# A change to a kernel

A Trainium2 kernel in Tile. Each change is traced through the code before it is run; then its result is given, and at the end why.

## The inputs

From the reference program:

~~~python
kernel_name = 'mk_macaron_d2_jaxref_r8_5292e3'
~~~

The reference program's inputs, by name, type and shape:

~~~text
L0_attn_x: float32 [2, 512, 512]
L0_attn_norm_w: float32 [512]
L0_attn_in_proj_w: float32 [18560, 512]
L0_attn_conv_w: float32 [10240, 4]
L0_attn_conv_b: float32 [10240]
L0_attn_dt_bias: float32 [128]
L0_attn_A_log: float32 [128]
L0_attn_Dp: float32 [128]
L0_attn_gnorm_w: float32 [8192]
L0_attn_out_proj_w: float32 [512, 8192]
L0_ffn_w1: int32 [5504, 64]
L0_ffn_s1: float32 [11008]
L0_ffn_w2: int32 [5504, 64]
L0_ffn_s2: float32 [11008]
L0_ffn_w3: int32 [5504, 64]
L0_ffn_s3: float32 [11008]
L1_attn_Wq: float32 [512, 512]
L1_attn_Wk: float32 [128, 512]
L1_attn_Wv: float32 [128, 512]
L1_attn_Wo: float32 [512, 512]
L1_ffn_Wq: float32 [64, 512]
L1_ffn_Wr: float32 [48, 64]
L1_ffn_aux_keys: float32 [128, 64]
L1_ffn_aux_values: float32 [128, 512]
L1_ffn_Wvd: float32 [32, 512]
L1_ffn_Wvu: float32 [512, 32]
L1_ffn_Wu1: float32 [128, 512]
L1_ffn_bu1: float32 [128]
L1_ffn_Wu2: float32 [1, 128]
L1_ffn_bu2: float32 [1]
L1_ffn_gate_w1: float32 []
L1_ffn_gate_bias: float32 []
L1_ffn_log_rel: float32 [128]
~~~

## The kernel

This version passes the check below. Parts that the changes do not touch are left out, as marked.

~~~python
from contextlib import ExitStack
import numpy as np
import concourse.bacc as bacc
import concourse.bass as bass
import concourse.tile as tile
from concourse import mybir
from concourse.bass_utils import run_bass_kernel_spmd as run_spmd
F32 = mybir.dt.float32
I32 = mybir.dt.int32
AF = mybir.ActivationFunctionType
ALU = mybir.AluOpType
AX = mybir.AxisListType
P = 128
NB, S, D = 2, 512, 512
NT = NB * S // P
NC = S // P
KD = D // P
EPS = 1e-5
HID = 1376
NHT = 11
NH, HP, NG = 128, 64, 8
PAIRS = NH // NG // 2
NPT = NH // 2
OT_HID, OT_B, OT_C, OT_DT = NPT, 2 * NPT, 2 * NPT + NG, 2 * NPT + 2 * NG
AH, AKV, HD = 32, 8, 16
BOT, RDIM, NSLOT, VB = 64, 48, 128, 32
BIG = 1e30
class Kernel:
    def __init__(self, tc, ctx, a, out):
        self.tc, self.nc, self.a, self.out = tc, tc.nc, a, out
        nc = self.nc
        self.const = ctx.enter_context(tc.tile_pool(name="const", bufs=1))
        self.xpool = ctx.enter_context(tc.tile_pool(name="xpool", bufs=1))
        self.wpool = ctx.enter_context(tc.tile_pool(name="wpool", bufs=20))
        self.w2pool = ctx.enter_context(tc.tile_pool(name="w2pool", bufs=12))
        self.dram = ctx.enter_context(
            tc.tile_pool(name="scratch", bufs=1, space=bass.MemoryType.DRAM)
        )
        self.psum = ctx.enter_context(
            tc.tile_pool(name="psum", bufs=2, space=bass.MemoryType.PSUM)
        )
        masks = self.const.tile([P, 6, P], F32, name="masks")
        nc.sync.dma_start(out=masks, in_=a["masks"])
        self.ident = masks[:, 0, :]
        self.upper = masks[:, 1, :]
        self.below = masks[:, 2, :]
        self.ones = masks[:, 3, :]
        self.future = masks[:, 4, :]
        self.rot = masks[:, 5, :]
        self.eps = self.const.tile([P, 2], F32, name="eps")
# ... lines 51 to 53 left out
        for t in range(NT):
            xt = self.xpool.tile([P, D], F32, name=f"x{t}", tag=f"x{t}")
            nc.sync.dma_start(out=xt, in_=a["x"][t * P : (t + 1) * P, :])
            self.x.append(xt)
    def ps(self, tag, shape, name):
        return self.psum.tile(shape, F32, tag=tag, name=name)
    def w(self, src, name):
        t = self.wpool.tile([P, KD, P], F32, tag="w", name=name)
        self.nc.sync.dma_start(out=t, in_=src)
        return t
    def w2(self, src, name):
        t = self.w2pool.tile([P, D], F32, tag="w2", name=name)
        self.nc.sync.dma_start(out=t, in_=src)
        return t
    def norm(self, pool, tag, each=None, gain=None):
        nc = self.nc
        mv = pool.tile([P, NT, 2], F32, tag="mv", name=f"mv_{tag}")
        rstd = pool.tile([P, NT], F32, tag="rstd", name=f"rstd_{tag}")
        for t in range(NT):
            st = pool.tile([P, 6], F32, tag="bnst", name=f"bnst_{tag}{t}", bufs=3)
            nc.vector.bn_stats(out=st, in_=self.x[t])
            nc.vector.bn_aggr(out=mv[:, t, :], in_=st)
        nc.scalar.activation(rstd, mv[:, :, 1], AF.Sqrt, bias=self.eps[:, 0:1])
        nc.vector.reciprocal(rstd, rstd)
        hT = [
            self.xpool.tile([P, KD, S], F32, tag=f"hT{b}", name=f"hT{b}_{tag}")
            for b in range(NB)
        ]
        for t in range(NT):
            h = pool.tile([P, D], F32, tag="h", name=f"h_{tag}{t}", bufs=3)
            nc.vector.tensor_scalar(
                out=h,
                in0=self.x[t],
                scalar1=mv[:, t, 0:1],
                scalar2=rstd[:, t : t + 1],
                op0=ALU.subtract,
                op1=ALU.mult,
            )
            if each is not None:
                h = each(t, h)
            pt = self.ps("tr", [P, KD, P], f"hps_{tag}{t}")
            for k in range(KD):
                nc.tensor.transpose(pt[:, k, :], h[:, k * P : (k + 1) * P], self.ident)
            c = t % NC
            dst = hT[t // NC][:, :, c * P : (c + 1) * P]
            if gain is None:
                nc.scalar.copy(dst, pt)
            else:
                nc.vector.tensor_tensor(
                    out=dst,
                    in0=pt,
                    in1=gain.unsqueeze(2).to_broadcast([P, KD, P]),
                    op=ALU.mult,
                )
        return hT
# ... lines 109 to 122 left out
    def unpack_in(self, pool, which, ht):
# ... lines 124 to 126 left out
        wi = pool.tile([P, KD, P], I32, tag="wi", name=f"wi{which}_{ht}", bufs=3)
        sc = pool.tile([P, KD, P], F32, tag="sc", name=f"sc{which}_{ht}", bufs=3)
        for half in range(2):
# ... lines 130 to 132 left out
        wt = self.wpool.tile([P, KD, P], F32, tag="w", name=f"w{which}_{ht}")
        for half in range(2):
# ... lines 135 to 138 left out
    def unpack_out(self, pool, ht):
        nc = self.nc
        wi = pool.tile([P, D], I32, tag="wi", name=f"wi2_{ht}", bufs=3)
        sc = pool.tile([P, D], F32, tag="sc", name=f"sc2_{ht}", bufs=3)
# ... lines 143 to 152 left out
        wt = self.w2pool.tile([P, D], F32, tag="w2", name=f"w2_{ht}")
        nc.vector.tensor_tensor(out=wt, in0=wi, in1=sc, op=ALU.mult)
        return wt
    def ffn(self, n):
        tc, nc = self.tc, self.nc
        first = n == 0
        if first:
            self.kept = {}
        def weight(which, ht):
            if first:
                t = (
                    self.unpack_out(pool, ht)
                    if which == 2
                    else self.unpack_in(pool, which, ht)
                )
                keep = self.dram.tile(
                    list(t.shape), F32, name=f"keep{which}_{ht}", tag=f"k{which}_{ht}"
                )
                nc.scalar.dma_start(out=keep, in_=t)
                self.kept[which, ht] = keep
                return t
            load = self.w2 if which == 2 else self.w
            return load(self.kept[which, ht], f"wk{which}_{ht}")
        with tc.tile_pool(name=f"ffn{n}", bufs=2) as pool:
            hT = self.norm(pool, f"f{n}")
            act = []
            for ht in range(NHT):
                w1, w3 = weight(1, ht), weight(3, ht)
                g = pool.tile([P, NB, S], F32, tag=f"act{ht}", name=f"act{n}_{ht}", bufs=1)
                for b in range(NB):
                    pa = self.ps("mm", [P, S], f"fa{n}_{ht}_{b}")
                    pb = self.ps("dd", [P, S], f"fb{n}_{ht}_{b}")
                    for dst, wt in ((pa, w1), (pb, w3)):
                        for k in range(KD):
                            nc.tensor.matmul(
                                dst, lhsT=wt[:, k, :], rhs=hT[b][:, k, :],
                                start=k == 0, stop=k == KD - 1,
                            )
                    th = pool.tile([P, S], F32, tag="th", name=f"th{n}_{ht}_{b}", bufs=3)
                    nc.scalar.activation(th, pa, AF.Tanh, scale=0.5)
                    nc.vector.scalar_tensor_tensor(
                        out=th, in0=th, scalar=1.0, in1=pa, op0=ALU.add, op1=ALU.mult
                    )
                    nc.vector.tensor_tensor(out=g[:, b, :], in0=th, in1=pb, op=ALU.mult)
                act.append(g)
            w2 = [weight(2, ht) for ht in range(NHT)]
            for t in range(NT):
                b, c = divmod(t, NC)
                po = self.ps("mm", [P, D], f"fo{n}_{t}")
                for ht in range(NHT):
                    nc.tensor.matmul(
                        po, lhsT=act[ht][:, b, c * P : (c + 1) * P], rhs=w2[ht],
                        start=ht == 0, stop=ht == NHT - 1,
                    )
                nc.vector.scalar_tensor_tensor(
                    out=self.x[t], in0=po, scalar=0.25, in1=self.x[t],
                    op0=ALU.mult, op1=ALU.add,
                )
    def ssm(self):
        tc = self.tc
        with ExitStack() as ctx:
            self.ssm_setup(ctx.enter_context(tc.tile_pool(name="ssm_keep", bufs=1)))
            self.sp = ctx.enter_context(tc.tile_pool(name="ssm", bufs=1))
            stages = [(g, b, q) for g in range(NG) for b in range(NB) for q in range(PAIRS)]
            ahead = None
            for at in stages:
                if at[2] == 0:
                    self.group_setup(*at[:2])
                cur = self.pair_in(*at)
                if ahead is not None:
                    self.pair_out(*ahead)
                ahead = cur
            self.pair_out(*ahead)
    def ssm_setup(self, sp):
        nc, a = self.nc, self.a
        small = sp.tile([P, 80 * 5 + 2 * NPT + KD], F32, name="small")
# ... lines 229 to 236 left out
        rows = sp.tile([P, 2, NH], F32, name="rows")
        nc.sync.dma_start(out=rows, in_=a["ssm_rows"].partition_broadcast(P))
        with self.tc.tile_pool(name="ssm_in", bufs=1) as tp:
            ms = tp.tile([P, NT], F32, name="ms")
            def each(t, h):
                nc.vector.tensor_tensor(out=self.x[t], in0=self.x[t], in1=h, op=ALU.add)
                sq = tp.tile([P, D], F32, tag="sqn", name=f"sqn{t}", bufs=2)
                m = ms[:, t : t + 1]
                nc.scalar.activation(sq, h, AF.Square, accum_out=m)
                nc.scalar.activation(m, m, AF.Sqrt, bias=self.eps[:, 0:1], scale=1.0 / D)
                nc.vector.reciprocal(m, m)
                nc.vector.tensor_scalar(
                    out=sq, in0=h, scalar1=m, scalar2=None, op0=ALU.mult
                )
                return sq
            self.hT = self.norm(tp, "s", each, gain)
            wdt = self.w(a["w_in"][OT_DT], "wdt")
            z = tp.tile([P, NT, NH], F32, name="z")
            e = tp.tile([P, NT, NH], F32, name="e")
            o = tp.tile([P, NT, NH], F32, name="o")
            self.dt = sp.tile([P, NT, NH], F32, name="dt")
            for t in range(NT):
                b, c = divmod(t, NC)
                pz = self.ps("mm", [P, NH], f"pz{t}")
# ... lines 261 to 280 left out
        self.A = sp.tile([P, NT, NH], F32, name="A")
# ... lines 282 to 286 left out
        for name, m in (("start", self.upper), ("end", self.below), ("whole", self.ones)):
            d = sp.tile([P, NT, NH], F32, name=f"dec_{name}")
            for b in range(NB):
                pd = self.ps("dd", [P, NC, NH], f"pd_{name}{b}")
# ... lines 291 to 294 left out
            self.dec.append(d)
    def project(self, wt, b, name):
        p = self.ps("mm", [P, S], name)
        for k in range(KD):
            self.nc.tensor.matmul(
                p, lhsT=wt[:, k, :], rhs=self.hT[b][:, k, :], start=k == 0, stop=k == KD - 1
            )
        return p
    def conv(self, wt, ct, b, out, name):
# ... lines 304 to 306 left out
        raw = sp.tile([P, S], F32, tag="raw", name=f"raw_{name}", bufs=2)
        acc = sp.tile([P, S], F32, tag="acc", name=f"acc_{name}", bufs=2)
        nc.scalar.copy(raw, p)
        nc.scalar.activation(acc, p, AF.Identity, bias=w[:, 4:5], scale=w[:, 3:4])
# ... lines 311 to 315 left out
        th = sp.tile([P, S], F32, tag="th", name=f"th_{name}", bufs=2)
# ... lines 317 to 320 left out
    def group_setup(self, g, b):
# ... lines 322 to 328 left out
        BT = sp.tile([P, S], F32, tag="BT", name=f"BT{n}", bufs=1)
        self.CT = sp.tile([P, S], F32, tag="CT", name=f"CT{n}", bufs=2)
        self.conv(self.gw[OT_B + g], NPT + g, b, BT, f"B{n}")
        self.conv(self.gw[OT_C + g], NPT + NG + g, b, self.CT, f"C{n}")
        pt = self.ps("tr", [P, NC, P], f"bt{n}")
        for c in range(NC - 1):
            nc.tensor.transpose(pt[:, c, :], BT[:, c * P : (c + 1) * P], self.ident)
        self.Btok = sp.tile([P, NC - 1, P], F32, tag="Btok", name=f"Btok{n}", bufs=2)
        nc.scalar.copy(self.Btok, pt[:, : NC - 1, :])
        pc = self.ps("tr", [P, NC, P], f"cb{n}")
# ... lines 339 to 341 left out
        self.CB = sp.tile([P, NC, P], F32, tag="CB", name=f"CB{n}", bufs=2)
# ... lines 343 to 346 left out
        self.ssum = sp.tile([P, S], F32, tag="ssum", name=f"ssum{n}", bufs=1)
    def heads(self, m, b, h0, n):
        v = m[:, b * NC : b * NC + n, h0 : h0 + 2]
        return v.unsqueeze(3).to_broadcast([P, n, 2, HP])
    def pair_in(self, g, b, q):
# ... lines 352 to 355 left out
        _, end, whole = self.dec
# ... lines 357 to 359 left out
        hid = sp.tile([P, S], F32, tag="hid", name=f"hid{n}", bufs=2)
        self.conv(self.gw[OT_HID + ct], ct, b, hid, f"h{n}")
        M = []
        for h in (h0, h0 + 1):
            ra = sp.tile([P, NC, P], F32, tag="ra", name=f"ra{h}_{b}", bufs=2)
# ... lines 365 to 370 left out
            pd = self.ps("dd", [P, NC, P], f"pd{h}_{b}")
            nc.tensor.matmul(pd, lhsT=self.below, rhs=ra, start=True, stop=True)
            m = sp.tile([P, NC, P], F32, tag="M", name=f"M{h}_{b}", bufs=4)
# ... lines 374 to 376 left out
        pt = self.ps("tr", [P, NC, P], f"ht{n}")
        for c in range(NC):
            nc.tensor.transpose(pt[:, c, :], hid[:, c * P : (c + 1) * P], self.ident)
        hc = sp.tile([P, NC, P], F32, tag="hc", name=f"hc{n}", bufs=2)
# ... lines 381 to 385 left out
        hd = sp.tile([P, NC - 1, P], F32, tag="hd", name=f"hd{n}", bufs=2)
# ... lines 387 to 390 left out
        pst = self.ps("tr", [P, NC, P], f"st{n}")
# ... lines 392 to 395 left out
        st = sp.tile([P, NC - 1, P], F32, tag="st", name=f"st{n}", bufs=2)
        nc.scalar.copy(st, pst[:, : NC - 1, :])
        for c in range(1, NC - 1):
            tmp = sp.tile([P, P], F32, tag="stt", name=f"stt{n}_{c}", bufs=2)
# ... lines 400 to 407 left out
        v = sp.tile([P, S], F32, tag="v", name=f"v{n}", bufs=2)
        nc.scalar.activation(v, pg, AF.Tanh, scale=0.5)
# ... lines 410 to 413 left out
    def pair_out(self, g, b, q, hid, M, hc, st, v, CT, ygs, ssum):
# ... lines 415 to 420 left out
        po = self.ps("tr", [P, NC, P], f"yo{n}")
# ... lines 422 to 426 left out
        yo = sp.tile([P, NC - 1, P], F32, tag="yo", name=f"yo{n}", bufs=2)
# ... lines 428 to 434 left out
        py = self.ps("y", [P, S], f"py{n}")
# ... lines 436 to 448 left out
        yg = sp.tile([P, S], F32, tag="yg", name=f"yg{n}", bufs=9)
# ... lines 450 to 455 left out
        else:
            sq = sp.tile([P, S], F32, tag="sq", name=f"sq{n}", bufs=1)
# ... lines 458 to 462 left out
    def group_out(self, g, b, ygs, ssum):
        nc, sp = self.nc, self.sp
        pr = self.ps("tr", [P, NC], f"pr{g}_{b}")
# ... lines 466 to 470 left out
        r = sp.tile([P, NC], F32, tag="r", name=f"r{g}_{b}", bufs=2)
# ... lines 472 to 485 left out
            po = self.ps("mm", [P, D], f"po{g}_{b}_{c}")
# ... lines 487 to 496 left out
    def memory_setup(self, pool):
        nc, a = self.nc, self.a
        m = self.m = {}
        for name, shape in (
            ("m_wq", [P, KD, BOT]), ("m_wr", [BOT, RDIM]), ("m_keys", [BOT, NSLOT]),
            ("m_vals", [P, KD, NSLOT]), ("m_wvd", [P, KD, VB]), ("m_wvu", [VB, D]),
            ("m_wu1", [P, KD, P]), ("m_cols", [P, 2]),
        ):
            m[name] = pool.tile(shape, F32, name=name)
            nc.sync.dma_start(out=m[name], in_=a[name])
        m["rel"] = pool.tile([P, NSLOT], F32, name="m_rel")
        nc.sync.dma_start(out=m["rel"], in_=a["m_rel"].partition_broadcast(P))
        sc = m["sc"] = pool.tile([P, 3], F32, name="m_sc")
        nc.sync.dma_start(out=sc, in_=a["m_sc"].partition_broadcast(P))
        nc.vector.tensor_scalar(out=sc, in0=sc, scalar1=0.5, scalar2=None, op0=ALU.mult)
        p = self.ps("tr", [P, S], "p_rk")
        nc.tensor.matmul(
            p[:RDIM, :NSLOT], lhsT=m["m_wr"], rhs=m["m_keys"], start=True, stop=True
        )
        m["rk"] = pool.tile([RDIM, NSLOT], F32, name="m_rk")
        nc.scalar.copy(m["rk"], p[:RDIM, :NSLOT])
        p = self.ps("tr", [P, S], "p_vd")
        for k in range(KD):
            nc.tensor.matmul(
                p[:VB, :NSLOT], lhsT=m["m_wvd"][:, k, :], rhs=m["m_vals"][:, k, :],
                start=k == 0, stop=k == KD - 1,
            )
        vd = pool.tile([VB, NSLOT], F32, name="m_vd")
        nc.scalar.copy(vd, p[:VB, :NSLOT])
        p = self.ps("tr", [P, D], "p_vu")
        nc.tensor.matmul(p, lhsT=vd, rhs=m["m_wvu"], start=True, stop=True)
        m["slots"] = pool.tile([P, D], F32, name="m_slots")
        nc.scalar.copy(m["slots"], p)
    def memory(self, n):
        nc, m = self.nc, self.m
        with self.tc.tile_pool(name=f"mem{n}", bufs=1) as pool:
            mv2 = pool.tile([P, NT, 2], F32, name=f"mv2_{n}")
            def each(t, h):
                st = pool.tile([P, 6], F32, tag="bn2", name=f"bn2_{n}{t}", bufs=3)
                nc.vector.bn_stats(out=st, in_=h)
                nc.vector.bn_aggr(out=mv2[:, t, :], in_=st)
                nc.vector.scalar_tensor_tensor(
                    out=self.x[t], in0=h, scalar=0.5, in1=self.x[t], op0=ALU.mult, op1=ALU.add
                )
                return h
            hT = self.norm(pool, f"m{n}", each)
            lv = pool.tile([P, NT], F32, name=f"lv{n}")
            nc.scalar.activation(lv, mv2[:, :, 1], AF.Ln, bias=self.ones[:, 0:1])
            tot = pool.tile([P, 1], F32, name=f"tot{n}")
            nc.vector.tensor_reduce(out=tot, in_=lv, axis=AX.X, op=ALU.add)
            pt = self.ps("tr", [P, 1], f"ptot{n}")
# ... lines 548 to 552 left out
            u = pool.tile([P, NT], F32, name=f"u{n}")
# ... lines 554 to 556 left out
            sums = pool.tile([P, NT], F32, name=f"wsum{n}")
            learned = self.ps("y", [P, NT], f"learned{n}")
            wT = []
            for b in range(NB):
                pz = self.ps("mm", [P, S], f"pz{n}_{b}")
# ... lines 562 to 566 left out
                z = pool.tile([P, S], F32, tag="z", name=f"z{n}_{b}", bufs=2)
                nc.scalar.activation(z, pz, AF.Identity, bias=m["m_cols"][:, 0:1])
                th = pool.tile([P, S], F32, tag="zt", name=f"zt{n}_{b}", bufs=2)
# ... lines 570 to 584 left out
                pq = self.ps("mm", [P, S], f"pq{n}_{b}")
# ... lines 586 to 590 left out
                q = pool.tile([BOT, S], F32, tag="q", name=f"q{n}_{b}", bufs=2)
                nc.scalar.copy(q, pq[:BOT])
                pr = self.ps("mm", [P, S], f"prq{n}_{b}")
                nc.tensor.matmul(pr[:RDIM], lhsT=m["m_wr"], rhs=q, start=True, stop=True)
                rq = pool.tile([RDIM, S], F32, tag="rq", name=f"rq{n}_{b}", bufs=2)
                nc.scalar.copy(rq, pr[:RDIM])
                pw = self.ps("tr", [P, NC, P], f"pw{n}_{b}")
                for c in range(NC):
                    t = b * NC + c
                    cs = slice(c * P, (c + 1) * P)
                    ps = self.ps("dd", [P, 2, NSLOT], f"psc{n}_{t}")
# ... lines 602 to 605 left out
                    sc, at = (
                        pool.tile([P, NSLOT], F32, tag=f"{x}", name=f"{x}{n}_{t}", bufs=2)
# ... lines 608 to 614 left out
                    top = pool.tile([P, 8], F32, tag="top", name=f"top{n}_{t}", bufs=2)
                    rest = pool.tile([P, NSLOT], F32, tag="rest", name=f"rest{n}_{t}", bufs=2)
# ... lines 617 to 631 left out
                w = pool.tile([P, NC, P], F32, tag="wT", name=f"wT{n}_{b}", bufs=2)
                nc.scalar.copy(w, pw)
                wT.append(w)
            g = pool.tile([P, NT], F32, name=f"gate{n}")
# ... lines 636 to 663 left out
                po = self.ps("mm", [P, D], f"pmo{n}_{t}")
                nc.tensor.matmul(po, lhsT=wT[b][:, c, :], rhs=m["slots"], start=True, stop=True)
# ... lines 666 to 669 left out
    def attention(self):
        nc, a = self.nc, self.a
        with self.tc.tile_pool(name="attn", bufs=1) as pool:
            rope = pool.tile([P, 2, S], F32, name="rope")
            nc.sync.dma_start(out=rope, in_=a["rope"])
            wv = self.w(a["a_wv"], "a_wv")
            ws = [self.w(a["a_wqk"][t], f"a_wqk{t}") for t in range(10)]
            hT = self.norm(pool, "a")
            qk = [pool.tile([P, NB, S], F32, name=f"qk{t}") for t in range(10)]
            V = [pool.tile([P, P], F32, name=f"V{t}") for t in range(NT)]
            order = [8, 9, *range(8)]
            for b in range(NB):
                for c in range(NC):
                    pv = self.ps("tr", [P, P], f"pv{b}_{c}")
                    for k in range(KD):
                        nc.tensor.matmul(
                            pv, lhsT=hT[b][:, k, c * P : (c + 1) * P], rhs=wv[:, k, :],
                            start=k == 0, stop=k == KD - 1,
                        )
                    nc.scalar.copy(V[b * NC + c], pv)
                for t in order:
                    p = self.ps("mm", [P, S], f"pqk{t}_{b}")
                    for k in range(KD):
                        nc.tensor.matmul(
                            p, lhsT=ws[t][:, k, :], rhs=hT[b][:, k, :],
                            start=k == 0, stop=k == KD - 1,
                        )
                    raw = pool.tile([P, S], F32, tag="raw", name=f"qraw{t}_{b}", bufs=3)
                    nc.scalar.mul(raw, p, 1.0 if t >= 8 else 0.25)
                    pr = self.ps("dd", [P, S], f"prot{t}_{b}")
                    nc.tensor.matmul(pr, lhsT=self.rot, rhs=raw, start=True, stop=True)
                    dst = qk[t][:, b, :]
                    nc.vector.tensor_tensor(out=dst, in0=pr, in1=rope[:, 1, :], op=ALU.mult)
                    nc.gpsimd.tensor_tensor(out=raw, in0=raw, in1=rope[:, 0, :], op=ALU.mult)
                    nc.gpsimd.tensor_tensor(out=dst, in0=dst, in1=raw, op=ALU.add)
            wo = [self.w2(a["a_wo"][k], f"a_wo{k}") for k in range(KD)]
            heads = [16 * (t // 4) + 4 * s + t % 4 for t in range(8) for s in range(4)]
            def scores(b, i, h, sums):
                t, s = h % 4 + 4 * (h // 16), h // 4 % 4
                rows = slice(32 * s, 32 * s + 32)
                nk = (i + 1) * P
                ps = self.ps("mm" if s % 2 else "dd", [P, S], f"s{b}_{i}_{h}")
                nc.tensor.matmul(
                    ps[:, :nk], lhsT=qk[t][rows, b, i * P : nk], rhs=qk[8 + t // 4][rows, b, :nk],
                    start=True, stop=True,
                )
                last = ps[:, i * P : nk]
                nc.vector.tensor_tensor(out=last, in0=last, in1=self.future, op=ALU.add)
                top = pool.tile([P, 1], F32, tag="top", name=f"top{b}_{i}_{h}", bufs=6)
                nc.vector.tensor_reduce(
                    out=top, in_=ps[:, :nk], axis=AX.X, op=ALU.max, negate=True
                )
                pr = pool.tile([P, S], F32, tag="pr", name=f"pr{b}_{i}_{h}", bufs=6)
                nc.scalar.activation(
                    pr[:, :nk], ps[:, :nk], AF.Exp, bias=top, accum_out=sums[:, h : h + 1]
                )
                return pr
            def values(b, i, h, pr, av):
                pt = self.ps("tr", [P, NC, P], f"pt{b}_{i}_{h}")
                for j in range(i + 1):
                    nc.tensor.transpose(pt[:, j, :], pr[:, j * P : (j + 1) * P], self.ident)
                prT = pool.tile([P, NC, P], F32, tag="prT", name=f"prT{b}_{i}_{h}", bufs=4)
                copy = nc.scalar.copy if h % 2 else nc.vector.tensor_copy
                copy(prT[:, : i + 1, :], pt[:, : i + 1, :])
                kv = slice(h // 4 * HD, (h // 4 + 1) * HD)
                for j in range(i + 1):
                    nc.tensor.matmul(
                        av[:, h, :], lhsT=prT[:, j, :], rhs=V[b * NC + j][:, kv],
                        start=j == 0, stop=j == i,
                    )
            def project(b, i, av, sums):
                nc.vector.reciprocal(sums, sums)
                o = pool.tile([P, AH, HD], F32, tag="o", name=f"o{b}_{i}", bufs=2)
                nc.vector.tensor_tensor(
                    out=o, in0=av, in1=sums.unsqueeze(2).to_broadcast([P, AH, HD]), op=ALU.mult
                )
                o = o.rearrange("p h d -> p (h d)")
                pt = self.ps("tr", [P, KD, P], f"pot{b}_{i}")
                for k in range(KD):
                    nc.tensor.transpose(pt[:, k, :], o[:, k * P : (k + 1) * P], self.ident)
                oT = pool.tile([P, KD, P], F32, tag="oT", name=f"oT{b}_{i}", bufs=2)
                nc.scalar.copy(oT, pt)
                po = self.ps("mm", [P, D], f"pao{b}_{i}")
                for k in range(KD):
                    nc.tensor.matmul(
                        po, lhsT=oT[:, k, :], rhs=wo[k], start=k == 0, stop=k == KD - 1
                    )
                xt = self.x[b * NC + i]
                nc.vector.tensor_tensor(out=xt, in0=po, in1=xt, op=ALU.add)
            def attend(b, i, h, pr, av, sums):
                values(b, i, h, pr, av)
                if h == heads[-1]:
                    project(b, i, av, sums)
            waiting = []
            for b in range(NB):
                for i in range(NC):
                    sums = pool.tile([P, AH], F32, tag="sums", name=f"sums{b}_{i}", bufs=3)
                    av = self.ps("y", [P, AH, HD], f"av{b}_{i}")
                    for h in heads:
                        waiting.append((b, i, h, scores(b, i, h, sums), av, sums))
                        if len(waiting) > 3:
                            attend(*waiting.pop(0))
            for one in waiting:
                attend(*one)
    def store(self):
        for t in range(NT):
            self.nc.sync.dma_start(out=self.out[t * P : (t + 1) * P, :], in_=self.x[t])
def body(tc, a, out):
    with ExitStack() as ctx:
        k = Kernel(tc, ctx, a, out)
        k.ffn(0)
        k.ssm()
        k.ffn(1)
        k.memory_setup(ctx.enter_context(tc.tile_pool(name="memory", bufs=1)))
        k.memory(0)
        k.attention()
        k.memory(1)
        k.store()
def masks():
    i = np.arange(P)
    m = np.zeros((P, 6, P), np.float32)
    m[:, 0] = i[:, None] == i[None]
    m[:, 1] = i[:, None] <= i[None]
    m[:, 2] = i[:, None] > i[None]
    m[:, 3] = 1
    m[:, 4] = np.where(i[:, None] < i[None], -BIG, 0)
    for s in range(0, P, 32):
        for d in range(HD // 2):
            m[s + d + HD // 2, 5, s + d] = -1
            m[s + d, 5, s + d + HD // 2] = 1
    return m
def rope():
    freq = np.float32(1.0) / np.float32(10000.0) ** (
        np.arange(0, HD, 2, dtype=np.float32) / np.float32(HD)
    )
    ang = np.outer(freq, np.arange(S, dtype=np.float32))
    head = np.zeros((32, 2, S), np.float32)
    for i, f in enumerate((np.cos, np.sin)):
        head[:HD, i] = np.tile(f(ang), (2, 1))
    return np.tile(head, (4, 1, 1))
def w_tiles(w):
    o, i = w.shape
    return w.reshape(o // P, P, i // P, P).transpose(0, 3, 2, 1)
def pad_hidden(v, axis):
    to = [(0, 0)] * v.ndim
    to[axis] = (0, NHT * P - HID)
    return np.pad(v, to)
def layout(v):
# ... lines 818 to 839 left out
        axis=1,
    )
    def rows_in(w):
        return w.T.reshape(-1, P, w.shape[0]).transpose(1, 0, 2)
# ... lines 844 to 852 left out
    a["m_sc"] = np.concatenate(
        [v[f"L1_ffn_{n}"].reshape(1) for n in ("bu2", "gate_w1", "gate_bias")]
    )
    q = v["L1_attn_Wq"].reshape(2, 4, 4, HD, D).transpose(0, 2, 1, 3, 4).reshape(8, 4, HD, D)
    k = v["L1_attn_Wk"].reshape(2, 4, HD, D)
    qk = np.pad(np.concatenate([q, k]), ((0, 0), (0, 0), (0, 32 - HD), (0, 0)))
    a["a_wqk"] = w_tiles(qk.reshape(10 * P, D))
    a["a_wv"] = w_tiles(v["L1_attn_Wv"])[0]
    a["a_wo"] = v["L1_attn_Wo"].T.reshape(KD, P, D)
    a["rope"] = rope()
    a["ssm_rows"] = np.stack([v["L0_attn_dt_bias"], v["L0_attn_A_log"]])
    return a
def kernel(**inputs):
# ... lines 866 to 868 left out
    for name, v in arrays.items():
        v = np.ascontiguousarray(v)
        given[f"in_{name}_dram"] = v
        aps[name] = nc.dram_tensor(
            f"in_{name}_dram", v.shape, mybir.dt.from_np(v.dtype), kind="ExternalInput"
        ).ap()
    out = nc.dram_tensor("out_0_dram", (NB * S, D), F32, kind="ExternalOutput").ap()
# ... lines 876 to 880 left out
~~~

## The check

Each version is built for the chip and then run in the instruction-level simulator with its race detector on. The run must end, and the outputs must be finite and agree with the reference within bounds. A version can fail by a data race, a semaphore race, a deadlock, NaN or inf, wrong values, a read of memory that it has not written, or a refusal by the build. The simulator fills memory that was never written with NaN and refuses most reads of bytes that still belong to an earlier tile. Tile gives a tile its slot at its first write; tiles of one tag take their slots in the order in which the code first writes them, while other ready work may be reordered; a deadlock over slots is found when the kernel is built.

## Change 1, to the kernel above

~~~diff
--- before.py
+++ after.py
@@ -1,4 +1,4 @@
-from contextlib import ExitStack
+from contextlib import ExitStack, contextmanager
 import numpy as np
 import concourse.bacc as bacc
 import concourse.bass as bass
@@ -6,6 +6,7 @@
 from concourse import mybir
 from concourse.bass_utils import run_bass_kernel_spmd as run_spmd
 F32 = mybir.dt.float32
+F32R = mybir.dt.float32r
 I32 = mybir.dt.int32
 AF = mybir.ActivationFunctionType
 ALU = mybir.AluOpType
@@ -31,22 +32,15 @@
         nc = self.nc
         self.const = ctx.enter_context(tc.tile_pool(name="const", bufs=1))
         self.xpool = ctx.enter_context(tc.tile_pool(name="xpool", bufs=1))
-        self.wpool = ctx.enter_context(tc.tile_pool(name="wpool", bufs=20))
-        self.w2pool = ctx.enter_context(tc.tile_pool(name="w2pool", bufs=12))
         self.dram = ctx.enter_context(
             tc.tile_pool(name="scratch", bufs=1, space=bass.MemoryType.DRAM)
         )
-        self.psum = ctx.enter_context(
-            tc.tile_pool(name="psum", bufs=2, space=bass.MemoryType.PSUM)
-        )
-        masks = self.const.tile([P, 6, P], F32, name="masks")
+        masks = self.const.tile([P, 4, P], F32, name="masks")
         nc.sync.dma_start(out=masks, in_=a["masks"])
         self.ident = masks[:, 0, :]
         self.upper = masks[:, 1, :]
         self.below = masks[:, 2, :]
         self.ones = masks[:, 3, :]
-        self.future = masks[:, 4, :]
-        self.rot = masks[:, 5, :]
         self.eps = self.const.tile([P, 2], F32, name="eps")
         nc.vector.memset(self.eps[:, 0:1], EPS)
         nc.vector.memset(self.eps[:, 1:2], 4.0 * EPS)
@@ -55,8 +49,22 @@
             xt = self.xpool.tile([P, D], F32, name=f"x{t}", tag=f"x{t}")
             nc.sync.dma_start(out=xt, in_=a["x"][t * P : (t + 1) * P, :])
             self.x.append(xt)
+    @contextmanager
+    def weights(self, name, w, w2):
+        with (
+            self.tc.tile_pool(name=f"w_{name}", bufs=w) as self.wpool,
+            self.tc.tile_pool(name=f"w2_{name}", bufs=w2) as self.w2pool,
+        ):
+            yield
+    @contextmanager
+    def banks(self, name, **tags):
+        with self.tc.tile_pool(name=name, bufs=2, space=bass.MemoryType.PSUM) as pool:
+            self.psum, self.tags = pool, tags
+            yield
     def ps(self, tag, shape, name):
-        return self.psum.tile(shape, F32, tag=tag, name=name)
+        if tag not in self.tags:
+            tag = "s"
+        return self.psum.tile(shape, F32, tag=tag, name=name, bufs=self.tags[tag])
     def w(self, src, name):
         t = self.wpool.tile([P, KD, P], F32, tag="w", name=name)
         self.nc.sync.dma_start(out=t, in_=src)
@@ -670,143 +678,251 @@
     def attention(self):
         nc, a = self.nc, self.a
         with self.tc.tile_pool(name="attn", bufs=1) as pool:
-            rope = pool.tile([P, 2, S], F32, name="rope")
+            rope = pool.tile([P, 4, S], F32, name="rope")
             nc.sync.dma_start(out=rope, in_=a["rope"])
+            future = pool.tile([P, S], F32, name="future")
+            nc.sync.dma_start(out=future, in_=a["a_future"])
+            spread = pool.tile([P, 7, P], F32R, name="spread")
+            pick = pool.tile([P, 8, P], F32R, name="pick")
             wv = self.w(a["a_wv"], "a_wv")
-            ws = [self.w(a["a_wqk"][t], f"a_wqk{t}") for t in range(10)]
+            ws = [self.w(a["a_wqk"][t], f"a_wqk{t}") for t in range(5)]
+            nc.gpsimd.dma_start(out=spread, in_=a["a_spread"])
+            nc.gpsimd.dma_start(out=pick, in_=a["a_pick"])
+            wo = [self.w2(a["a_wo"][k], f"a_wo{k}") for k in range(KD)]
             hT = self.norm(pool, "a")
-            qk = [pool.tile([P, NB, S], F32, name=f"qk{t}") for t in range(10)]
-            V = [pool.tile([P, P], F32, name=f"V{t}") for t in range(NT)]
-            order = [8, 9, *range(8)]
-            for b in range(NB):
+            q2 = [pool.tile([P, NB, S], F32R, name=f"q2_{t}") for t in range(8)]
+            k2 = [[pool.tile([P, NB, S], F32R, name=f"k2_{t}{i}") for i in range(2)] for t in range(2)]
+            V = [pool.tile([P, AKV, 32], F32, name=f"V{t}") for t in range(NT)]
+            for t in range(NT):
+                nc.gpsimd.memset(V[t], 0.0)
+                nc.gpsimd.memset(V[t][:, :, HD : HD + 1], 1.0)
+            nm = [pool.tile([P, 4, 32], F32, name=f"nm{i}") for i in range(2)]
+            for n in nm:
+                nc.gpsimd.memset(n, 0.0)
+            mT = [pool.tile([P, S], F32R, name=f"mT{b}") for b in range(NB)]
+            def parts(hi, lo, x):
+                nc.scalar.copy(hi, x)
+                nc.vector.tensor_tensor(out=lo, in0=x, in1=hi, op=ALU.subtract)
+            def project(b):
                 for c in range(NC):
-                    pv = self.ps("tr", [P, P], f"pv{b}_{c}")
+                    pv = self.ps("s", [P, AKV, HD], f"pv{b}_{c}")
                     for k in range(KD):
                         nc.tensor.matmul(
                             pv, lhsT=hT[b][:, k, c * P : (c + 1) * P], rhs=wv[:, k, :],
                             start=k == 0, stop=k == KD - 1,
                         )
-                    nc.scalar.copy(V[b * NC + c], pv)
-                for t in order:
-                    p = self.ps("mm", [P, S], f"pqk{t}_{b}")
+                    nc.scalar.copy(V[b * NC + c][:, :, :HD], pv)
+                for u in (4, 0, 1, 2, 3):
+                    n = f"{u}_{b}"
+                    p = self.ps("pq", [P, 2, S], f"pqk{n}")
                     for k in range(KD):
                         nc.tensor.matmul(
-                            p, lhsT=ws[t][:, k, :], rhs=hT[b][:, k, :],
+                            p[:, 0, :], lhsT=ws[u][:, k, :], rhs=hT[b][:, k, :],
                             start=k == 0, stop=k == KD - 1,
                         )
-                    raw = pool.tile([P, S], F32, tag="raw", name=f"qraw{t}_{b}", bufs=3)
-                    nc.scalar.mul(raw, p, 1.0 if t >= 8 else 0.25)
-                    pr = self.ps("dd", [P, S], f"prot{t}_{b}")
-                    nc.tensor.matmul(pr, lhsT=self.rot, rhs=raw, start=True, stop=True)
-                    dst = qk[t][:, b, :]
-                    nc.vector.tensor_tensor(out=dst, in0=pr, in1=rope[:, 1, :], op=ALU.mult)
-                    nc.gpsimd.tensor_tensor(out=raw, in0=raw, in1=rope[:, 0, :], op=ALU.mult)
-                    nc.gpsimd.tensor_tensor(out=dst, in0=dst, in1=raw, op=ALU.add)
-            wo = [self.w2(a["a_wo"][k], f"a_wo{k}") for k in range(KD)]
-            heads = [16 * (t // 4) + 4 * s + t % 4 for t in range(8) for s in range(4)]
-            def scores(b, i, h, sums):
-                t, s = h % 4 + 4 * (h // 16), h // 4 % 4
-                rows = slice(32 * s, 32 * s + 32)
+                    hi, lo = (
+                        pool.tile([P, S], F32R, tag=x, name=f"{x}{n}", bufs=2) for x in ("hi", "lo")
+                    )
+                    parts(hi, lo, p[:, 0, :])
+                    for i, x in enumerate((hi, lo)):
+                        nc.tensor.matmul(
+                            p[:, 1, :], lhsT=spread[:, 0, :], rhs=x, start=i == 0, stop=i == 1
+                        )
+                    f = 0 if u < 4 else 2
+                    r1, r2 = (
+                        pool.tile([P, S], F32, tag=x, name=f"{x}{n}", bufs=2) for x in ("r1", "r2")
+                    )
+                    for i, r in enumerate((r1, r2)):
+                        nc.vector.tensor_tensor(
+                            out=r, in0=p[:, i, :], in1=rope[:, f + i, :], op=ALU.mult
+                        )
+                    nc.gpsimd.tensor_tensor(out=r1, in0=r1, in1=r2, op=ALU.add)
+                    hi, lo = (
+                        pool.tile([P, S], F32R, tag=x, name=f"r{x}{n}", bufs=2) for x in ("hi", "lo")
+                    )
+                    parts(hi, lo, r1)
+                    pd = None
+                    for half in range(2):
+                        pd = self.ps("pq", [P, 2, S], f"pd{n}_{half}") if u == 4 or half == 0 else pd
+                        if u == 4:
+                            for i, x in enumerate((hi, lo)):
+                                nc.tensor.matmul(
+                                    pd[:, i, :], lhsT=spread[:, 5 + half, :], rhs=x,
+                                    start=True, stop=True,
+                                )
+                                (nc.scalar.copy if i else nc.vector.tensor_copy)(
+                                    k2[half][i][:, b, :], pd[:, i, :]
+                                )
+                        else:
+                            for i, x in enumerate((hi, lo)):
+                                nc.tensor.matmul(
+                                    pd[:, half, :], lhsT=spread[:, 1 + 2 * half + i, :], rhs=x,
+                                    start=i == 0, stop=i == 1,
+                                )
+                            (nc.scalar.copy if half else nc.vector.tensor_copy)(
+                                q2[2 * u + half][:, b, :], pd[:, half, :]
+                            )
+            slots = [slice(32 * s, 32 * s + 32) for s in range(4)]
+            def maxima(b, i, ts):
                 nk = (i + 1) * P
-                ps = self.ps("mm" if s % 2 else "dd", [P, S], f"s{b}_{i}_{h}")
-                nc.tensor.matmul(
-                    ps[:, :nk], lhsT=qk[t][rows, b, i * P : nk], rhs=qk[8 + t // 4][rows, b, :nk],
-                    start=True, stop=True,
-                )
-                last = ps[:, i * P : nk]
-                nc.vector.tensor_tensor(out=last, in0=last, in1=self.future, op=ALU.add)
-                top = pool.tile([P, 1], F32, tag="top", name=f"top{b}_{i}_{h}", bufs=6)
-                nc.vector.tensor_reduce(
-                    out=top, in_=ps[:, :nk], axis=AX.X, op=ALU.max, negate=True
-                )
-                pr = pool.tile([P, S], F32, tag="pr", name=f"pr{b}_{i}_{h}", bufs=6)
-                nc.scalar.activation(
-                    pr[:, :nk], ps[:, :nk], AF.Exp, bias=top, accum_out=sums[:, h : h + 1]
-                )
-                return pr
-            def values(b, i, h, pr, av):
-                pt = self.ps("tr", [P, NC, P], f"pt{b}_{i}_{h}")
-                for j in range(i + 1):
-                    nc.tensor.transpose(pt[:, j, :], pr[:, j * P : (j + 1) * P], self.ident)
-                prT = pool.tile([P, NC, P], F32, tag="prT", name=f"prT{b}_{i}_{h}", bufs=4)
-                copy = nc.scalar.copy if h % 2 else nc.vector.tensor_copy
-                copy(prT[:, : i + 1, :], pt[:, : i + 1, :])
-                kv = slice(h // 4 * HD, (h // 4 + 1) * HD)
-                for j in range(i + 1):
-                    nc.tensor.matmul(
-                        av[:, h, :], lhsT=prT[:, j, :], rhs=V[b * NC + j][:, kv],
-                        start=j == 0, stop=j == i,
-                    )
-            def project(b, i, av, sums):
-                nc.vector.reciprocal(sums, sums)
-                o = pool.tile([P, AH, HD], F32, tag="o", name=f"o{b}_{i}", bufs=2)
+                top = tops[b, i]
+                for t in ts:
+                    ps = [self.ps("pq", [P, 2, S], f"s{b}_{i}_{t}_{x}") for x in range(2)]
+                    for j in range(2):
+                        for s, rows in enumerate(slots):
+                            nc.tensor.matmul(
+                                ps[s // 2][:, s % 2, :nk],
+                                lhsT=q2[t][rows, b, i * P : nk], rhs=k2[t // 4][j][rows, b, :nk],
+                                start=j == 0, stop=j == 1,
+                            )
+                    for s in range(4):
+                        x = ps[s // 2][:, s % 2, :nk]
+                        junk = pool.tile([P, S], F32, tag="junk", name=f"j{b}_{i}_{t}_{s}", bufs=2)
+                        nc.vector.tensor_tensor_reduce(
+                            out=junk[:, :nk], in0=x, in1=future[:, S - nk :], scale=1.0,
+                            scalar=-3e38, op0=ALU.add, op1=ALU.max, accum_out=top[:, s, t : t + 1],
+                        )
+                if ts[-1] == 7:
+                    hi = pool.tile([P, 4, 8], F32R, tag="mh", name=f"mh{b}_{i}", bufs=2)
+                    nc.vector.tensor_scalar(
+                        out=hi, in0=top, scalar1=-1.0, scalar2=None, op0=ALU.mult
+                    )
+                    n = nm[i % 2][:, :, :16].rearrange("p s (t x) -> p s t x", x=2)
+                    nc.vector.tensor_copy(n[:, :, :, 0], hi)
+                    nc.vector.scalar_tensor_tensor(
+                        out=n[:, :, :, 1], in0=top, scalar=-1.0, in1=hi,
+                        op0=ALU.mult, op1=ALU.subtract,
+                    )
+                    pt = self.ps("s", [P, P], f"pm{b}_{i}")
+                    nc.tensor.transpose(
+                        pt, nm[i % 2].rearrange("p s r -> p (s r)"), self.ident
+                    )
+                    nc.vector.tensor_copy(mT[b][:, i * P : nk], pt)
+            def values(b, t):
+                av = self.ps("s", [P, S], f"av{b}_{t}")
+                for j in range(NC):
+                    nq = S - j * P
+                    ks = slice(j * P, (j + 1) * P)
+                    ps = [self.ps("pq", [P, 2, S], f"w{b}_{j}_{t}_{x}") for x in range(2)]
+                    w = pool.tile([P, 4, S], F32, tag="w", name=f"w{b}_{j}_{t}", bufs=2)
+                    for x in range(3):
+                        for s, rows in enumerate(slots):
+                            l = pick[rows, t, :] if x == 2 else k2[t // 4][x][rows, b, ks]
+                            r = mT[b][rows, j * P :] if x == 2 else q2[t][rows, b, j * P :]
+                            nc.tensor.matmul(
+                                ps[s // 2][:, s % 2, :nq], lhsT=l, rhs=r, start=x == 0, stop=x == 2
+                            )
+                    for x in range(2):
+                        nc.scalar.activation(w[:, 2 * x : 2 * x + 2, :nq], ps[x][:, :, :nq], AF.Exp)
+                    nc.gpsimd.affine_select(
+                        out=w[:, :, :P], in_=w[:, :, :P], pattern=[[0, 4], [1, P]],
+                        compare_op=ALU.is_ge, fill=0.0, base=0, channel_multiplier=-1,
+                    )
+                    for s, rows in enumerate(slots):
+                        nc.tensor.matmul(
+                            av[rows, j * P :], lhsT=V[b * NC + j][:, t // 4 * 4 + s, :],
+                            rhs=w[:, s, :nq], start=j == 0, stop=j == NC - 1,
+                        )
+                o = pool.tile([P, S], F32, tag="oraw", name=f"oraw{b}_{t}", bufs=2)
+                nc.scalar.copy(o, av)
+                pt = self.ps("s", [P, NC, 4, 32], f"po{b}_{t}")
+                for c in range(NC):
+                    nc.tensor.transpose(
+                        pt[:, c, :, :].rearrange("p s d -> p (s d)"), o[:, c * P : (c + 1) * P],
+                        self.ident,
+                    )
+                r = pool.tile([P, NC, 4], F32, tag="r", name=f"r{b}_{t}", bufs=2)
+                nc.vector.reciprocal(r, pt[:, :, :, HD])
                 nc.vector.tensor_tensor(
-                    out=o, in0=av, in1=sums.unsqueeze(2).to_broadcast([P, AH, HD]), op=ALU.mult
-                )
-                o = o.rearrange("p h d -> p (h d)")
-                pt = self.ps("tr", [P, KD, P], f"pot{b}_{i}")
-                for k in range(KD):
-                    nc.tensor.transpose(pt[:, k, :], o[:, k * P : (k + 1) * P], self.ident)
-                oT = pool.tile([P, KD, P], F32, tag="oT", name=f"oT{b}_{i}", bufs=2)
-                nc.scalar.copy(oT, pt)
-                po = self.ps("mm", [P, D], f"pao{b}_{i}")
-                for k in range(KD):
-                    nc.tensor.matmul(
-                        po, lhsT=oT[:, k, :], rhs=wo[k], start=k == 0, stop=k == KD - 1
-                    )
-                xt = self.x[b * NC + i]
-                nc.vector.tensor_tensor(out=xt, in0=po, in1=xt, op=ALU.add)
-            def attend(b, i, h, pr, av, sums):
-                values(b, i, h, pr, av)
-                if h == heads[-1]:
-                    project(b, i, av, sums)
-            waiting = []
-            for b in range(NB):
-                for i in range(NC):
-                    sums = pool.tile([P, AH], F32, tag="sums", name=f"sums{b}_{i}", bufs=3)
-                    av = self.ps("y", [P, AH, HD], f"av{b}_{i}")
-                    for h in heads:
-                        waiting.append((b, i, h, scores(b, i, h, sums), av, sums))
-                        if len(waiting) > 3:
-                            attend(*waiting.pop(0))
-            for one in waiting:
-                attend(*one)
+                    out=O[b][:, :, t, :].rearrange("p c (s d) -> p c s d", d=HD),
+                    in0=pt[:, :, :, :HD],
+                    in1=r.unsqueeze(3).to_broadcast([P, NC, 4, HD]), op=ALU.mult,
+                )
+            def out(b):
+                for c in range(NC):
+                    o = O[b][:, c].rearrange("p t d -> p (t d)")
+                    pt = self.ps("s", [P, KD, P], f"pot{b}_{c}")
+                    for k in range(KD):
+                        nc.tensor.transpose(pt[:, k, :], o[:, k * P : (k + 1) * P], self.ident)
+                    oT = pool.tile([P, KD, P], F32, tag="oT", name=f"oT{b}_{c}", bufs=2)
+                    nc.scalar.copy(oT, pt)
+                    po = self.ps("s", [P, D], f"pao{b}_{c}")
+                    for k in range(KD):
+                        nc.tensor.matmul(
+                            po, lhsT=oT[:, k, :], rhs=wo[k], start=k == 0, stop=k == KD - 1
+                        )
+                    xt = self.x[b * NC + c]
+                    nc.vector.tensor_tensor(out=xt, in0=po, in1=xt, op=ALU.add)
+            tops = {
+                (b, i): pool.tile([P, 4, 8], F32, name=f"top{b}_{i}") for b in range(NB) for i in range(NC)
+            }
+            O = [
+                pool.tile([P, NC, 8, 4 * HD], F32, tag="O", name=f"O{b}") for b in range(NB)
+            ]
+            project(0)
+            for i in range(NC):
+                maxima(0, i, range(8))
+            project(1)
+            for t in range(8):
+                values(0, t)
+                maxima(1, t // 2, range(t % 2 * 4, t % 2 * 4 + 4))
+            out(0)
+            for t in range(8):
+                values(1, t)
+            out(1)
     def store(self):
         for t in range(NT):
             self.nc.sync.dma_start(out=self.out[t * P : (t + 1) * P, :], in_=self.x[t])
 def body(tc, a, out):
     with ExitStack() as ctx:
         k = Kernel(tc, ctx, a, out)
-        k.ffn(0)
-        k.ssm()
-        k.ffn(1)
-        k.memory_setup(ctx.enter_context(tc.tile_pool(name="memory", bufs=1)))
-        k.memory(0)
-        k.attention()
-        k.memory(1)
+        four = {"mm": 2, "dd": 2, "tr": 2, "y": 2}
+        with k.banks("psum_a", **four):
+            with k.weights("a", 20, 12):
+                k.ffn(0)
+                k.ssm()
+                k.ffn(1)
+            k.memory_setup(ctx.enter_context(tc.tile_pool(name="memory", bufs=1)))
+            k.memory(0)
+        with k.banks("psum_b", pq=3, s=2), k.weights("b", 6, 4):
+            k.attention()
+        with k.banks("psum_c", **four):
+            k.memory(1)
         k.store()
 def masks():
     i = np.arange(P)
-    m = np.zeros((P, 6, P), np.float32)
+    m = np.zeros((P, 4, P), np.float32)
     m[:, 0] = i[:, None] == i[None]
     m[:, 1] = i[:, None] <= i[None]
     m[:, 2] = i[:, None] > i[None]
     m[:, 3] = 1
-    m[:, 4] = np.where(i[:, None] < i[None], -BIG, 0)
-    for s in range(0, P, 32):
+    return m
+def spreads():
+    m = np.zeros((P, 7, P), np.float32)
+    for s in range(0, P, HD):
         for d in range(HD // 2):
-            m[s + d + HD // 2, 5, s + d] = -1
-            m[s + d, 5, s + d + HD // 2] = 1
+            m[s + d + HD // 2, 0, s + d] = -1
+            m[s + d, 0, s + d + HD // 2] = 1
+    for half in range(2):
+        for s in range(4):
+            for d in range(HD):
+                i, o = 64 * half + HD * s + d, 32 * s + d
+                m[i, 1 + 2 * half, o] = m[i, 2 + 2 * half, o + HD] = 1
+                m[i, 5 + half, o] = m[i, 5 + half, o + HD] = 1
     return m
+def picks():
+    m = np.zeros((4, 32, 8, P), np.float32)
+    for t in range(8):
+        m[:, 2 * t : 2 * t + 2, t] = 1
+    return m.reshape(P, 8, P)
 def rope():
     freq = np.float32(1.0) / np.float32(10000.0) ** (
         np.arange(0, HD, 2, dtype=np.float32) / np.float32(HD)
     )
     ang = np.outer(freq, np.arange(S, dtype=np.float32))
-    head = np.zeros((32, 2, S), np.float32)
-    for i, f in enumerate((np.cos, np.sin)):
-        head[:HD, i] = np.tile(f(ang), (2, 1))
-    return np.tile(head, (4, 1, 1))
+    head = np.stack([np.tile(f(ang), (2, 1)) for f in (np.cos, np.sin)], axis=1)
+    head = np.concatenate([head * np.float32(0.25), head], axis=1)
+    return np.tile(head, (P // HD, 1, 1)).astype(np.float32)
 def w_tiles(w):
     o, i = w.shape
     return w.reshape(o // P, P, i // P, P).transpose(0, 3, 2, 1)
@@ -853,12 +969,15 @@
     a["m_sc"] = np.concatenate(
         [v[f"L1_ffn_{n}"].reshape(1) for n in ("bu2", "gate_w1", "gate_bias")]
     )
-    q = v["L1_attn_Wq"].reshape(2, 4, 4, HD, D).transpose(0, 2, 1, 3, 4).reshape(8, 4, HD, D)
-    k = v["L1_attn_Wk"].reshape(2, 4, HD, D)
-    qk = np.pad(np.concatenate([q, k]), ((0, 0), (0, 0), (0, 32 - HD), (0, 0)))
-    a["a_wqk"] = w_tiles(qk.reshape(10 * P, D))
+    order = [16 * (t // 4) + 4 * s + t % 4 for t in range(8) for s in range(4)]
+    q = v["L1_attn_Wq"].reshape(AH, HD, D)[order].reshape(AH * HD, D)
+    a["a_wqk"] = w_tiles(np.concatenate([q, v["L1_attn_Wk"]]))
+    a["a_spread"], a["a_pick"] = spreads(), picks()
+    i = np.arange(P)
+    a["a_future"] = np.zeros((P, S), np.float32)
+    a["a_future"][:, S - P :] = np.where(i[:, None] < i[None], -BIG, 0)
     a["a_wv"] = w_tiles(v["L1_attn_Wv"])[0]
-    a["a_wo"] = v["L1_attn_Wo"].T.reshape(KD, P, D)
+    a["a_wo"] = v["L1_attn_Wo"].T.reshape(AH, HD, D)[order].reshape(KD, P, D)
     a["rope"] = rope()
     a["ssm_rows"] = np.stack([v["L0_attn_dt_bias"], v["L0_attn_A_log"]])
     return a
~~~

### Trace

1. Hunks in order.
- Imports: `contextmanager`, `F32R`.
- `__init__`: `wpool`, `w2pool`, `psum` leave; `masks` shrinks to 4 planes.
- `weights`, `banks`, `ps`: scoped pools; unknown tags map to "s"; bufs per tag.
- `attention` setup: `rope` [P,4,S], `future`, F32R `spread`, `pick`, `q2` (8), `k2` (4), `mT` (2), `V` [P,8,32], `nm`.
- `project`: "pq" tiles of [P,2,S]; SBUF tags hi, lo, r1, r2.
- `maxima`: row-tiled scores, tags junk, mh, tiles `tops`.
- `values`: transposed scores, tags w, oraw, r, PSUM `av` on "s".
- `out`, tag "O", the new call order.
- `body`: psum_a, psum_b (pq=3, s=2), psum_c; weights 20/12, then 6/4.
- Host: masks, spreads, picks, rope, head `order`, `a_future`, `a_wo`.

2. PSUM banks. A "pq" tile is 2×512×4 = 4096 bytes, 2 banks; three slots take 6. Each "s" tile is at most 2048 bytes; two slots take 2. The total is 8 of 8. psum_a and psum_c hold four tags × 2 = 8 banks, and each closes before the next opens.

3. Pool nesting. Is a pool left open across a close? `ctx.enter_context(tc.tile_pool(name="memory"))` opens inside `k.banks("psum_a")` and outlives it, but the two lie in different memories. Within SBUF, w_a and w2_a close before "memory" opens, and w_b, w2_b and "attn" nest inside it. The printed `memory` lines call neither `self.w` nor `self.w2`; the rest of `memory` is left out.

4. Weight slots. `wv` plus five `ws` is 6 on bufs 6; `wo` is 4 on bufs 4. No slot is reused.

5. SBUF per partition during attention, in bytes.
- Outside the pool: masks 2048; x 8×2048 = 16384; hT 2×8192 = 16384; w_b 12288; w2_b 8192. Sum 55296.
- "memory": m_wq 1024, m_wr 192, m_keys 512, m_vals 2048, m_wvd 512, m_wvu 2048, m_wu1 2048, rel 512, rk 512, vd 512, slots 2048, small ones 20. Sum 11988.
- "attn": rope 8192, future 2048, spread 3584, pick 4096, h 6144, q2 32768, k2 16384, V 8192, nm 1024, mT 4096, hi/lo/r1/r2 16384, junk 4096, mh 256, w 16384, oraw 4096, r 128, O 8192, oT 4096, tops 1024, norm statistics about 200. Sum about 141400.
- Total about 208700. The Trainium skill, page "SBUF — State Buffer", gives about 208 KiB usable, 212992 bytes. The margin is about 4300 bytes; about fifteen tiny slots padded to 32 or even 128 bytes cost under 2000. It fits, with `O` in one slot only.

6. Tag "O". The line is `pool.tile([P, NC, 8, 4 * HD], F32, tag="O", name=f"O{b}")` with no `bufs`, and the pool has `bufs=1`. O0 and O1 share one slot. Can O1 wait on itself? O0 is first written in `values(0, 0)` and last read by the transposes of `out(0)`. O1 is first written in `values(1, 0)`, after `out(0)` in code. `out(0)` takes its "s" tiles pot0_c and pao0_c before av1_0 in write order. Nothing in `out(0)` needs O1, so the slot frees.

7. "s" slots in `values`. av0_0 is freed by `nc.scalar.copy(o, av)`; po0_0 takes the other slot and is freed by the write of O. At t=1, `maxima(1, 0, range(4, 8))` adds pm1_0, whose only reader is the copy into `mT[1]`. At most two tiles must live together. In `out`, pot is freed by the copy to oT before pao accumulates.

8. "pq" slots. In `project`, u=4: p, pd_0, pd_1, three tiles; p's last readers (r1, r2) precede the pd writes. For u<4, `pd` is made at half 0 and reused at half 1 in its other bank. In `maxima` and `values` two tiles are live per trip, with one spare. No cycle.

9. Tags hi/lo, bufs 2. The first pair is read by the rotation matmuls; the second pair, from `parts(hi, lo, r1)`, takes the other slot. The next u reuses the first slot after its matmuls. r1 is read only by that `parts`. Closed.

10. Row tiles and banks. The Trainium skill, page "PSUM — Partial Sum Buffer", warns that different row tiles writing one bank collide. Slot s writes `ps[s // 2][:, s % 2, :nk]`: s=0..3 land in four banks. Across trips a bank's reuse waits for its readers. `av[rows, j * P :]` uses full K=128 and column tiles in four quadrants of one bank, each with its own `start=j == 0`; the same page makes quadrants independent. j=0 writes columns 0:512, j=3 adds to 384:512.

11. Who writes before each read.
- `V`: memset to 0, ones at column 16, copy into :16. The GpSimd memsets cover the same partitions per core.
- `nm`: zeroed; columns :16 are rewritten per i, and 16:32 stay 0.
- `tops[1, i]`: t=0 writes ts 0..3, t=1 writes 4..7, then `ts[-1] == 7` reads all. i runs 0..3 as t//2.
- `mT[1]` is complete after t=7, before `values(1, 0)`.
- `w[:, :, :P]` lies within `:nq`, since nq is 512, 384, 256, 128.
- `av`: all 128 partitions, since each lhsT has M=32.

12. Values. For q tile t=2u+half, spread 1+2·half moves hi to rows 32s+d and spread 2+2·half moves lo to 32s+16+d. k2 hi and lo each hold k duplicated in both 16-row halves. The two matmuls sum (qh+ql)·kh + (qh+ql)·kl. Head order[4t+s] = 16(t//4)+4s+t%4 has kv head 4(t//4)+s, which matches `k2[t // 4]` slot s and `V[..][:, t // 4 * 4 + s, :]`. Transposed `nm` row 32s+2t+x holds −max parts; `pick` has ones on rows 2t and 2t+1, so each query column gains −max. `future[:, S - nk :]` puts the mask on the last 128 columns. `affine_select` keeps f − p ≥ 0, query ≥ key. O's order (t, s, d) matches `a_wo[order]`. Rope planes 0,1 carry 0.25 for u<4; f=2 serves u=4.

13. Can Exp overflow? In the diagonal block the future entries are exponentiated before masking: score minus the causal max can be positive. fp32 overflow needs an excess above about 88. The fill then replaces those entries with 0 and does not multiply them, so an inf would live only in `w` until the select. The weight scale is not printed; with normalised h and the 0.25 factor, such an excess is unlikely.

14. Operand legality. `spread` and `pick` cast to float32r through `nc.gpsimd.dma_start`, which the Trainium skill, page "DMA: Bandwidth & Descriptors", requires. Every matmul pairs F32R with F32R, or F32 with F32. All F32R operands come from engine writes or casting DMAs. F32R outputs use 128 columns and even free sizes. GpSimd touches SBUF only. Vector ops take one PSUM tensor each. `parts` on bank 0 of p: the ScalarE copy precedes the VectorE subtract through `hi`. On float32r with 32-row tiles, and on a build check of float32r accumulation, the Trainium skill does not say; this stays open.

15. Weighing. No printed line gives a certain fault. Ranked possibilities: a build refusal, from float32r operand rules, the `tensor_tensor_reduce` or `affine_select` arguments, or the thin SBUF margin; then an inf in `w`. The riskiest new access is the shared slot of O0 and O1, closed by `out(0)` standing before `values(1, 0)`. The forecast is a pass, with refusal as the main alternative.

Verdict before the run: it passes the check (chance of passing: 57 in 100).

### Result

The version produced NaN or inf.

~~~text
NonfiniteError: dt.float32@w0_0_0_0_16111_set:[[1024, 128], [1, 1024]]_acted has 23 nonfinite elements, 0.017547607421875%
~~~

## Trying a fix

Step 13 named this fault and judged it unlikely. The 23 nonfinite elements of `w0_0_0_0` are `Exp` results for batch 0, block 0, trip 0, first PSUM pair, before `affine_select`. A repair must bound the diagonal block before `Exp`; a clamp leaves every causal weight alone.

~~~diff
--- before.py
+++ after.py
@@ -814,4 +814,8 @@
                             )
                     for x in range(2):
+                        nc.vector.tensor_scalar(
+                            out=ps[x][:, :, :P], in0=ps[x][:, :, :P], scalar1=1.0, scalar2=None,
+                            op0=ALU.min,
+                        )
                         nc.scalar.activation(w[:, 2 * x : 2 * x + 2, :nq], ps[x][:, :, :nq], AF.Exp)
                     nc.gpsimd.affine_select(
~~~

Causal entries have their row maximum subtracted, so they stay near or below 0 and the clamp at 1.0 does not touch them. Future entries give at most e, which `affine_select` then replaces by 0. Only the first 128 columns hold future keys. No tile is added; the clamp is one more access in place, which Tile orders. A later fault hidden by this one, in values or bounds, is the remaining risk. Chance of passing: 83 in 100.

The patched version passed the check.

The pass confirms that the overflow before the select was the only fault the check found in the failing version; the patched version was not run on a chip. The clamp cures the fault: no future entry reaches `Exp` above 1.0. It gives up a direct step from the score matmuls to `Exp`, since VectorE now rewrites part of each bank in between. By the code, adding -BIG times `self.below` there would also bound the future entries.

## Why change 1 failed

The deciding rule comes from the check and its message: a nonfinite `Exp` result fails, whatever overwrites it later. Before the change, `scores` added `self.future` to `last` before both the maximum and the `Exp`, so every argument was at most 0.

On a chip, `fill=0.0` would likely replace the inf before the `av` matmuls, so only the checker objects; this is not run.

The trace in hindsight. Step 13 found the place and played it down, and step 15 kept "an inf in `w`" only below a build refusal.

It wrote "an inf would live only in `w` until the select". That holds, but it does not excuse the inf, since the check lists NaN or inf among its faults.

It then wrote "with normalised h and the 0.25 factor, such an excess is unlikely". Only `hT` is normalised. `q2` and `k2` come through `ws`, so no printed line bounds a score.

The printed code showed the risk: the new order gives up the old bound for 8128 future entries per head in each diagonal block. The patched version restores a bound, 1.0 in place of 0, and keeps the select.

Step 15 ranked a build refusal above the inf and, among new accesses, named the slot of O as riskiest; the build accepted the kernel and the patched version passed with that slot unchanged. The sums of steps 2 and 5 recount correctly. Step 9's "r1 is read only by that `parts`" is false, since the GpSimd add reads `r1` in place before it; nothing here turns on it.

To carry over. When a change moves a mask from before an `Exp` to after it while the subtracted maximum still leaves the masked entries out, check that every `Exp` argument, masked entries included, stays below fp32 overflow, about 88. A later fill does not stop the inf from being produced and reported.
